# A change to a kernel

A Trainium2 kernel in raw Bass. Each change is traced through the code before it is run; then its result is given, and at the end why.

## The inputs

The reference program's inputs, by name, type and shape:

~~~text
x: float32 [8, 128, 256]
ctx_2048: float32 [8, 128, 256]
mask_Bx1x2048_fk1: float32 [8, 1, 256]
mask_BxS2_bk0: bool [8, 128]
L0_xattn_Wq: float32 [128, 128]
L0_xattn_bq: float32 [128]
L0_xattn_Wk: float32 [128, 128]
L0_xattn_bk: float32 [128]
L0_xattn_Wv: float32 [128, 128]
L0_xattn_bv: float32 [128]
L0_ffn_gate_w: float32 [256, 8]
L0_ffn_gate_b: float32 [8]
L0_ffn_w1: float32 [8, 256, 1024]
L0_ffn_b1: float32 [8, 1024]
L0_ffn_w2: float32 [8, 1024, 256]
L0_ffn_b2: float32 [8, 256]
L1_xattn_context_lens: int32 [1]
L1_xattn_Wq: float32 [256, 256]
L1_xattn_bq: float32 [256]
L1_xattn_gq: float32 [256]
L1_xattn_Wk: float32 [256, 256]
L1_xattn_bk: float32 [256]
L1_xattn_gk: float32 [256]
L1_xattn_Wv: float32 [256, 256]
L1_xattn_bv: float32 [256]
L1_xattn_Wk_img: float32 [256, 256]
L1_xattn_bk_img: float32 [256]
L1_xattn_gk_img: float32 [256]
L1_xattn_Wv_img: float32 [256, 256]
L1_xattn_bv_img: float32 [256]
L1_xattn_Wo: float32 [256, 256]
L1_xattn_bo: float32 [256]
L1_ffn_W1: float32 [1024, 256]
L1_ffn_b1: float32 [1024]
L1_ffn_W2: float32 [256, 1024]
L1_ffn_b2: float32 [256]
L1_ffn_s_act1: float32 [1]
L1_ffn_s_act2: float32 [1]
L2_xattn_Wq: float32 [256, 2048]
L2_xattn_Wk: float32 [256, 2048]
L2_xattn_Wv: float32 [256, 2048]
L2_xattn_Wo: float32 [2048, 256]
L2_ffn_W: float32 [256, 256]
L2_ffn_b: float32 [256]
L2_ffn_lora_A: float32 [8, 16, 256]
L2_ffn_lora_B: float32 [8, 256, 16]
L2_ffn_gate_w: float32 [8, 256]
L2_ffn_gate_b: float32 [8]
L3_ffn_attn_norm_w: float32 [256]
L3_ffn_q_w: float32 [2048, 256]
L3_ffn_k_w: float32 [512, 256]
L3_ffn_v_w: float32 [512, 256]
L3_ffn_o_w: float32 [256, 2048]
L3_ffn_q_norm_w: float32 [128]
L3_ffn_k_norm_w: float32 [128]
L3_ffn_ffn_norm_w: float32 [256]
L3_ffn_gate_w: float32 [8, 256]
L3_ffn_wg: float32 [8, 176, 256]
L3_ffn_wu: float32 [8, 176, 256]
L3_ffn_wd: float32 [8, 256, 176]
~~~

## The kernel

This version passes the check below. Parts that the changes do not touch are left out, as marked.

~~~python
from contextlib import ExitStack
import numpy as np
import concourse.bass as bass
from concourse import mybir
F32 = mybir.dt.float32
BF16 = mybir.dt.bfloat16
U8 = mybir.dt.uint8
U32 = mybir.dt.uint32
I32 = mybir.dt.int32
ALU = mybir.AluOpType
ACT = mybir.ActivationFunctionType
AX = mybir.AxisListType
B, T, D = 8, 128, 256
NT = B * T
KD = D // 128
# ... lines 16 to 26 left out
class Arena:
    def __init__(self, base):
        self.base, self.at = base, 0
    def view(self, shape, dtype=F32):
        n = int(np.prod(shape[1:]))
        words = {F32: n, BF16: (n + 1) // 2, U8: (n + 3) // 4}[dtype]
        assert self.at + words <= self.base.shape[1], (self.at + words, self.base.shape)
        flat = self.base[0:shape[0], self.at:self.at + words]
        self.at += words
# ... lines 36 to 44 left out
def build(nc, x, ctx, ctxT, mask, maskT, kvmask, a_wqT, a_wkT, a_wvT, a_bq, a_bk, a_bv, a_sel,
# ... lines 46 to 50 left out
    with ex:
# ... lines 52 to 55 left out
        P = ex.enter_context(nc.psum_tensor("P", [128, 8, 512], F32))
# ... lines 57 to 60 left out
        CT = sb("CT", [128, KD, NT + T])
# ... lines 62 to 80 left out
        def wait_alone(eng, signal, value):
# ... lines 82 to 84 left out
            eng.wait_ge(signal, value)
# ... lines 86 to 128 left out
        third.at = 8192
# ... lines 130 to 148 left out
        bvb = sm.view([128, 128])
        selm = sm.view([128, 4, 128])
        tmT = sm.view([128, B, 2])
        Vt = sm.view([128, 2, 128])
        negM = sm.view([128, H, 2])
        mres = sm.view([128, H, 2])
        Mp = sm.view([128, 3, H, 2], BF16)
        mTs = sm.view([96, 128], BF16)
        SCR = nc.dram_tensor("scr_qk", (B, 3, 2, 128, D), BF16, kind="Internal").ap()
        SCRE = nc.dram_tensor("scr_e", (B, 2, 18, D), BF16, kind="Internal").ap()
        SCR1 = nc.dram_tensor("scr_1", (3, H * D), BF16, kind="Internal").ap()
        (a_ld, a_msk, a_exs, a_exd, a_one, a_zero, a_qk, a_qkf, a_p, a_parts, a_scr, a_p1, a_max, a_m, a_x,
         a_mp, a_mt, a_mtc, a_mrow, a_p2, a_e, a_pv, a_cc, a_v, a_vp, a_rt, a_rz, a_o, a_ot, a_tmq) = (
            sem("a_" + n) for n in ("ld msk exs exd one zero qk qkf p parts scr p1 max m x mp mt mtc mrow p2 e "
                                    "pv cc v vp rt rz o ot tmq").split())
        a_stk = [[sem(f"a_stk{p}{half}") for half in range(2)] for p in range(3)]
        LEAD = H + 8
        STEPS = B * H + LEAD + 16
        a_ldv, a_qb, a_ve, a_ab, a_free = map(sem, ("a_ldv", "a_qb", "a_ve", "a_ab", "a_free"))
# ... lines 168 to 179 stand in the diff
        def key_take(act, p):
            act.wait_ge(k_pe, p + 1)
            if p >= 4:
                act.wait_ge(k_st[p % 4], 16 * (p // 4))
            act.activation(k_out[p % 4], P[:, key_bank(p), :], ACT.Copy).then_inc(k_ev, 1)
        def key_store(act, p):
            g, r, j = key_place(p)
# ... lines 187 to 196 stand in the diff
            mask_row = mask.rearrange("b d -> (b d)").rearrange("(a n) -> a n", a=1)
            TMf = TM.rearrange("p b d -> p (b d)")
            sp.dma_start(msk8, mask).then_inc(a_msk, 16)
            sp.dma_start(X[:, 0:2, :], x_cbt[:, 0:2, :]).then_inc(a_msk, 16)
            for dst, src in ((wqT, a_wqT), (wkT, a_wkT), (bqk[:, 0:1], a_bq), (bqk[:, 1:2], a_bk),
                             (CX[:, 0:2, :], ctx_cbt[:, 0:2, :]), (TMf[:, 0:2 * D], rows(mask_row[:, 0:2 * D]))):
                sp.dma_start(dst, src).then_inc(a_ld, 16)
            sp.dma_start(X[:, 2:4, :], x_cbt[:, 2:4, :]).then_inc(ld_x, 16)
            ctx_t = ctxT.rearrange("(k p) n -> p k n", p=128)
            sp.dma_start(CT[:, :, 0:512], ctx_t[:, :, 0:512]).then_inc(k_w[0], 16)
            key_weights(sp, 0)
            sp.dma_start(CT[:, :, 512:NT], ctx_t[:, :, 512:NT]).then_inc(k_ct, 16)
            sp.dma_start(idf[:, :], ident).then_inc(ld_id, 16)
            sp.dma_start(CX[:, 2:4, :], ctx_cbt[:, 2:4, :]).then_inc(ld_c, 16)
            for dst, src in ((wvT, a_wvT), (bvb, rows(a_bv)), (tmT, maskT)):
                sp.dma_start(dst, src).then_inc(a_ldv, 16)
        def s0_behind(sp, n):
            TMf = TM.rearrange("p b d -> p (b d)")
            if n == 1:
# ... lines 216 to 258 left out
            for n in range(1, B):
                if 3 <= n + 1 < B:
                    s0_stack(sp, n + 1, 1)
                if n + 2 < B:
                    split_out(n + 2)
                    s0_stack(sp, n + 2, 0)
        DRAIN = B * H - LEAD + 2
        def second_bank(i):
            return 2 + i % 2 if i < DRAIN else (2, 3, 0, 1)[i % 4]
        def s0_pe(pe):
            def project(n):
                pe.wait_ge(xn_ready, n + 1)
                if n == 0:
                    pe.wait_ge(a_ld, 96)
                else:
                    pe.wait_ge(a_qb, n)
                if n == 2:
                    pe.wait_ge(ld_c, 16)
# ... lines 277 to 283 stand in the diff
                if n == 0:
                    pe.wait_ge(a_ldv, 48)
                else:
                    pe.wait_ge(a_mtc, n)
                for c in range(2):
                    v = pe.matmul(P[:, 6, c * 128:c * 128 + 128], CX[:, n, c * 128:c * 128 + 128], wvT,
                                  start=True, stop=True)
                v.then_inc(a_v, 1)
            def scores(n, h):
                if h % 8 == 0:
                    pe.wait_ge(a_stk[n % 3][h // 8], 128 * (n // 3) + 128)
                if n > 0 or h > 1:
                    pe.wait_ge(a_max, H * n + h - 1)
                for c in range(2):
                    t = pe.matmul(P[:, h % 2, c * D:c * D + D], QS[n % 3][0:90, h, c * 128:c * 128 + 128],
                                  KS[n % 3][0:90, h, :], start=True, stop=True)
                t.then_inc(a_p1, 1)
            def turned(n, h):
# ... lines 302 to 306 left out
                if i < 2:
                    pe.wait_ge(k_ev, K1 - 1 + i)
                if i >= DRAIN + 2:
                    pe.wait_ge(a_e, i - 3)
                elif i >= DRAIN:
                    pe.wait_ge(a_max, H * B)
                elif i >= 2:
                    pe.wait_ge(a_e, i - 1)
                for c in range(2):
                    t = pe.matmul(P[:, second_bank(i), c * D:c * D + D], KS[n % 3][0:93, h, c * 128:c * 128 + 128],
                                  QS[n % 3][0:93, h, :], start=True, stop=True)
                t.then_inc(a_p2, 1)
            def weigh(n, q):
                if q == 0:
                    pe.wait_ge(a_vp, n + 1)
                    if n > 0:
                        pe.wait_ge(a_ab, n)
                pe.wait_ge(a_e, H * n + 4 * q + 4)
                s = q // 2
# ... lines 326 to 332 stand in the diff
                        t = pe.matmul(P[32 * r:32 * r + 32, bank, s * D:s * D + D], VP[n % 2][:, c, h, :],
                                      ER[:, h % 8, c, :], start=(q % 2 == 0 and c == 0),
                                      stop=(q % 2 == 1 and c == 1))
                t.then_inc(a_pv, 1)
            def place(n):
                pe.wait_ge(a_ab, n + 1)
                if n == 0:
                    pe.wait_ge(a_ldm, 32)
                if n > 0:
                    pe.wait_ge(a_o, n)
                for what in range(2):
                    for s in range(2):
                        t = pe.matmul(P[:, 7, what * D:what * D + D], selm[:, 2 * what + s, :], AB[:, s, :],
                                      start=(s == 0), stop=(s == 1))
                t.then_inc(a_ot, 1)
            def place_last(s):
                pe.wait_ge(a_ab, B + s)
                if s == 0:
                    pe.wait_ge(a_o, B - 1)
                    pe.wait_ge(a_mtc, B)
                for what, bank in enumerate((7, 6)):
                    t = pe.matmul(P[:, bank, 0:D], selm[:, 2 * what + s, :], AB[:, s, :], start=(s == 0), stop=(s == 1))
                if s == 1:
                    t.then_inc(a_ot, 1)
            def turn_maxima(n):
                if n == 0:
                    pe.wait_ge(cst_v, 1)
                pe.wait_ge(a_mp, n + 1)
# ... lines 361 to 386 stand in the diff
                    scores(n, h)
                m, g = divmod(step - LEAD, H)
# ... lines 389 to 400 stand in the diff
                    values(n)
                if h == 2 and 0 < n <= B:
                    turn_maxima(n - 1)
                if g in (5, 9, 13) and 0 <= m < B:
                    weigh(m, g // 4 - 1)
                if g == 1 and 0 < m <= B:
                    weigh(m - 1, 3)
                if g == 3 and 0 < m < B:
                    place(m - 1)
                if (m, g) == (B - 1, 15):
                    place_last(0)
            place_last(1)
        def s0_masks(dve):
            dve.tensor_scalar(exr[:, 0], msk8, -NEG, None, ALU.mult).then_inc(a_exs, 1)
            dve.tensor_scalar(exr[:, 1], msk8, NEG, -NEG, ALU.mult, ALU.add).then_inc(a_exs, 1)
            dve.tensor_scalar(exr[:, 2], msk8, -1.0, 1.0, ALU.mult, ALU.add).then_inc(a_exs, 1)
            k9 = exk.rearrange("b (w i j) t -> b w i j t", w=2, i=3)
            q9 = exq.rearrange("b (w i j) t -> b w i j t", w=2, i=3)
# ... lines 419 to 440 left out
        def s0_dve(dve):
            def finish(m, h):
# ... lines 443 to 446 left out
                elif h == 3:
# ... lines 448 to 451 left out
                elif h == 4:
                    dve.wait_ge(a_o, m + 1)
                    dve.tensor_tensor(X[:, m, :], X[:, m, :], Ya, ALU.add).then_inc(a_x, 1)
                elif h == 5:
                    dve.wait_ge(a_x, m + 1)
                    dve.bn_stats(lstat[:, 0, :], X[:, m, :]).then_inc(ln_st, 1)
                elif h == 6:
                    dve.wait_ge(ln_st, call + 1)
                    dve.bn_aggr(lmv[:, 0, :], lstat[:, 0, :]).then_inc(ln_mv, 1)
                elif h == 7:
                    dve.wait_ge(ln_mv, call + 1)
                    dve.tensor_scalar(lve[:, 0, :], lmv[:, 0, 1:2], EPS_LN, None, ALU.add).then_inc(ln_ve, 1)
                elif h == 10:
# ... lines 465 to 503 left out
        def s0_act(act):
# ... lines 505 to 529 left out
            key_take(act, 0)
            key_store(act, 0)
            act.dma_start(X[:, 4:8, :], x.rearrange("b c t -> c b t")[:, 4:8, :]).then_inc(ld_x2, 16)
            key_take(act, 1)
            key_store(act, 1)
            key_weights(act, 1)
            act.wait_ge(a_exd, 32)
            for p in range(2, K0):
                if p in (2, 4):
                    s0_extra(act, 0, p // 2 - 1)
                key_take(act, p)
                key_store(act, p)
# ... lines 542 to 553 left out
                if s == 0:
                    act.wait_ge(a_ot, B - 1)
                act.activation(AB[:, s, :], P[:, 4 + s, s * D:s * D + D], ACT.Copy).then_inc(a_ab, 1)
            for step in range(STEPS):
                n, h = divmod(step, H)
                m, g = divmod(step - LEAD, H)
                if 0 <= m < B:
                    i = H * m + g
                    act.wait_ge(a_p2, i + 1)
                    if i >= 8:
                        act.wait_ge(a_pv, (i - 8) // 4 + 1)
                    act.activation(ER[:, g % 8], P[:, second_bank(i), :].rearrange("p (c t) -> p c t", c=2),
                                   ACT.Exp).then_inc(a_e, 1)
                if step < LEAD and step % 2:
                    key_take(act, K0 + step // 2)
                    key_store(act, K0 + step // 2)
                if h == 3 and n + 2 < B:
                    queries_keys(n + 2)
                if h == 4 and 0 < n <= B:
# ... lines 573 to 584 stand in the diff
                    take_last(0)
            take_last(1)
            act.wait_ge(a_x, B - 1)
            act.wait_ge(a_ot, B)
            act.activation(Ya, P[:, 7, 0:D], ACT.Copy).then_inc(a_ab, 1)
        def s0_pool(pool):
            def split(n):
                pool.wait_ge(a_qb, n + 1)
                if n == 0:
                    pool.wait_ge(a_ld, 96)
                else:
                    pool.wait_ge(a_scr, 16 * n)
                if n == 2:
                    pool.wait_ge(a_ldm, 16)
                pool.tensor_tensor(qkf, qkb, TM[:, n:n + 1, :].broadcast_to([128, 2, D]), ALU.mult).then_inc(a_qkf, 1)
                pool.wait_ge(a_qkf, n + 1)
                pool.tensor_copy(parts[:, 0], qkf).then_inc(a_p, 1)
                pool.wait_ge(a_p, 3 * n + 1)
                pool.tensor_tensor(qkr, qkf, parts[:, 0], ALU.subtract).then_inc(a_p, 1)
# ... lines 604 to 705 left out
        def gate_steps(dve, at):
            k = [at]
# ... lines 708 to 757 left out
        def s1_sp(sp):
            def weights1(j, e):
                sp.dma_start(w1x[j % 3], b_w1[bass.ds(e, 1)].rearrange("a p n -> p (a n)")).then_inc(b_w[j % 3], 16)
            def weights2(j, e):
                sp.dma_start(w2x[j % 3], b_w2[bass.ds(e, 1)].rearrange("a p (f d) -> p (a f) d", f=FC)).then_inc(
                    b_w[j % 3], 16)
            sp.wait_ge(cst_p, 5)
            sp.wait_ge(b_pos, POS0 + 8)
            for j in range(NB):
                e = sp.value_load(eb[0:1, j:j + 1], min_val=0, max_val=NE - 1)
                if j >= 3:
                    sp.wait_ge(b_h, FC * (j - 2))
                weights1(j, e)
                if j == 1:
                    sp.wait_ge(b_xg[0], 16)
                if j >= 3:
                    sp.wait_ge(b_dn, B + j - 2)
                weights2(j, e)
                if j == 6:
# ... lines 777 to 783 stand in the diff
            for b in range(B):
                sp.dma_start(G2[:, b], YD[0:2 * NT, :].rearrange("(w b p) d -> b p w d", w=2, p=128)[b]).then_inc(
                    b_ga[b // 2][0], 16)
        def experts(eng, body):
            with eng.Fori(0, 3) as i:
                body(i, False)
            body(3, True)
        def ranks_pe(pe, done):
            seen = sel.rearrange("p b e -> p (b e)")
            pe.matmul(P[:, 7, 0:B * NE], upper, seen, start=True, stop=False)
            for b in range(B - 1):
                pe.matmul(P[:, 7, NE * b + NE:B * NE].rearrange("p (b e) -> p b e", e=NE), ones_b,
                          sel[:, b:b + 1, :].broadcast_to([128, B - 1 - b, NE]), start=False, stop=(b == B - 2))
            for b in range(B):
                m = pe.matmul(P[:, 6, 0:NE], ones_b, sel[:, b, :], start=(b == 0), stop=(b == B - 1))
            m.then_inc(done, 1)
        def slots_pe(pe, done):
            for i in range(2 * B):
                m = pe.matmul(P[:, 1, 0:3 * NB], inlane[:, i, :], inblock[:, i].rearrange("p c j -> p (c j)"),
                              start=(i == 0), stop=(i == 2 * B - 1))
            m.then_inc(done, 1)
# ... lines 805 to 810 stand in the diff
            pe.wait_ge(g_step, 14)
            for b in range(B):
                m = pe.transpose(P[0:NE, 5 - b // 4, b % 4 * T:b % 4 * T + T], comb[:, b, :], idf[:, :])
# ... lines 814 to 819 stand in the diff
            for b in range(4):
                bias(b)
            pe.wait_ge(cst_p, 5)
            pe.wait_ge(b_pos, POS0 + 13)
            slots_pe(pe, b_rank)
            for b in range(4, B):
                bias(b)
            def turn(j):
                pe.wait_ge(b_xg[j % 4], 16 * (j // 4) + 16)
                if j >= 2:
                    pe.wait_ge(b_xt, XT0 + j - 1)
                for k in range(KD):
                    m = pe.transpose(P[:, 4 + j % 2, k * 128:k * 128 + 128], xg[j % 4][:, k * 128:k * 128 + 128], idf[:, :])
                m.then_inc(b_tr, 1)
            def up(j):
                pe.wait_ge(b_w[j % 3], 32 * (j // 3) + 32)
                pe.wait_ge(b_xt, XT0 + j + 1)
                if j >= 2:
                    pe.wait_ge(b_h, FC * (j - 1))
                for f in range(FC):
                    for k in range(KD):
                        m = pe.matmul(P[:, 2 * (j % 2) + f // 4, f % 4 * 128:f % 4 * 128 + 128],
                                      w1x[j % 3][:, k * F0 + f * 128:k * F0 + f * 128 + 128], xgT[j % 2][:, k, :],
                                      start=(k == 0), stop=(k == KD - 1))
                    m.then_inc(b_up, 1)
            def down(j):
                if j >= 2:
                    pe.wait_ge(b_y, Y0 + j - 1)
                for f in range(FC):
                    pe.wait_ge(b_h, FC * j + f + 1)
# ... lines 850 to 858 stand in the diff
                if j + 2 < NB:
                    turn(j + 2)
                if j + 1 < NB:
# ... lines 862 to 875 stand in the diff
                        act.wait_ge(b_up, FC * j + f + 4)
                    if f == 0 and j >= 2:
                        act.wait_ge(b_dn, B + j - 1)
                    act.activation(hT[j % 2][:, f, :], P[:, 2 * (j % 2) + f // 4, f % 4 * 128:f % 4 * 128 + 128],
                                   ACT.Gelu_apprx_tanh, bias=w1x[j % 3][:, 2 * F0 + f:2 * F0 + f + 1]).then_inc(b_h, 1)
        def route_dve(dve, pos, pos0, rank, rank0, loaded, at):
            k = [pos0]
            def step(ins):
                k[0] += 1
                ins.then_inc(pos, 1)
                dve.wait_ge(pos, k[0])
            def over_b(v):
                return v.rearrange("p (b a) -> p b a", a=1).broadcast_to([128, B, NE])
            def over_e(v):
                return v.rearrange("p (a e) -> p a e", a=1).broadcast_to([v.shape[0], B, NE])
            def over_j(v):
                return v.rearrange("p (i a) -> p i a", a=1).broadcast_to([128, 2 * B, NB])
            dve.wait_ge(rank, rank0 + 1)
            dve.wait_ge(loaded, at)
# ... lines 895 to 968 left out
        def first_half(dve, b):
            signal, at = b_ga[b // 2]
            dve.wait_ge(signal, at + 32)
# ... lines 972 to 983 left out
        def s1_pool(pool):
# ... lines 985 to 990 left out
            for signal in (b_sc, *b_xg):
                pool.sem_clear(signal)
# ... lines 993 to 1015 left out
        def before(n, k=1, j=None):
# ... lines 1017 to 1022 left out
        ar3.at = 2304
# ... lines 1024 to 1039 left out
        after = Arena(big3)
        after.at = ar3.at
# ... lines 1042 to 1053 left out
        (d_ld, d_st, d_q, d_up, d_h, d_hs, d_hq_, d_dn, d_yb, d_acc) = (
# ... lines 1055 to 1074 left out
        def s2_sp(sp):
# ... lines 1076 to 1080 left out
            for dst, src in ((d_w1f, d_w1.rearrange("(k p) f -> p k f", p=128)),
                             (d_w2f, d_w2.rearrange("(f p) d -> p f d", p=128)), (d_b1c, d_b1), (d_b2b, rows(d_b2)),
                             (d_sc[:, 0:1], rows(d_s1)), (d_sc[:, 1:2], rows(d_s2))):
                sp.dma_start(dst, src).then_inc(d_ld, 16)
        D_READY = 43
        def prepare(dve, j):
# ... lines 1087 to 1090 left out
            b1a, b1r, b1m, b1s = d_bs
            def step(ins, count):
                ins.then_inc(d_st, 1)
                dve.wait_ge(d_st, count)
            def limit(b, inv, a, n):
                step(ts(b, b, inv, 2.0 ** 31, ALU.mult, ALU.min), n)
                step(ts(b, b, -2.0 ** 31, None, ALU.max), n + 1)
                step(ts(a, b, -1.0, None, ALU.mult), n + 2)
                step(tt(a, a, b, ALU.max), n + 3)
            def rounded(a, r, m, n):
                step(ts(r, a, 2.0 ** 23, None, ALU.add), n)
                step(ts(r, r, 2.0 ** 23, None, ALU.subtract), n + 1)
                step(tt(r, r, a, ALU.subtract), n + 2)
                step(ts(m, a, 2.0 ** 23, None, ALU.is_lt), n + 3)
                step(tt(r, r, m, ALU.mult), n + 4)
            def signed(b, scale, r, s, n):
                step(ts(s, b, 0.0, 2.0, ALU.is_ge, ALU.mult), n)
                step(ts(s, s, -1.0, None, ALU.add), n + 1)
                step(tt(r, r, s, ALU.mult), n + 2)
# ... lines 1110 to 1121 stand in the diff
                step(dve.reciprocal(d_sc[:, 6:8], d_sc[:, 0:2]), 6)
                step(tt(d_sc[:, 8:10], d_sc[:, 0:2], d_sc[:, 2:4], ALU.mult), 7)
                step(dve.reciprocal(d_sc[:, 10:12], d_sc[:, 8:10]), 8)
                step(tt(d_sc[:, 12:13], d_sc[:, 8:9], d_sc[:, 7:8], ALU.mult), 9)
            elif j == 10:
                step(ts(w1, w1, d_sc[:, 4:5], 7.0, ALU.mult, ALU.min), 10)
            elif j == 11:
                step(ts(w1, w1, -8.0, ROUND, ALU.max, ALU.add), 11)
            elif j == 12:
                step(ts(q1, w1, ROUND, None, ALU.subtract), 12)
            elif j == 13:
                step(ts(w2, w2, d_sc[:, 5:6], 7.0, ALU.mult, ALU.min), 13)
            elif j == 14:
                step(ts(w2, w2, -8.0, ROUND, ALU.max, ALU.add), 14)
            elif j == 15:
                step(ts(q2, w2, ROUND, None, ALU.subtract), 15)
            elif j == 16:
                limit(d_b1c, d_sc[:, 10:11], b1a, 16)
            elif j == 17:
                rounded(b1a, b1r, b1m, 20)
            elif j == 18:
                signed(d_b1c, d_sc[:, 12:13], b1r, b1s, 25)
            elif j == 19:
                limit(d_b2b, d_sc[:, 11:12], b2a_, 30)
            elif j == 20:
                rounded(b2a_, b2r, b2m, 34)
            elif j == 21:
                signed(d_b2b, d_sc[:, 9:10], b2r, b2s, 39)
        QK_BANK, V_BANK = ([4 * (n == 1) + i for n in range(B)] for i in range(2))
        def s23_pe(pe):
            def project_context(n):
# ... lines 1153 to 1157 left out
                for w, dst in ((1, P[:, QK_BANK[n], D:2 * D]), (2, P[:, V_BANK[n], 0:D])):
                    for k in range(KD):
                        pe.matmul(dst, CT[:, k, n * T:n * T + T], cw[:, k, w * D:w * D + D], start=(k == 0),
# ... lines 1161 to 1233 left out
            def up(n, i):
                if i == 0:
# ... lines 1236 to 1238 left out
                    elif n > 0:
# ... lines 1240 to 1257 left out
            for w in WINDOWS:
# ... lines 1259 to 1263 left out
                if not odd:
# ... lines 1265 to 1271 left out
                    elif k == -2:
# ... lines 1273 to 1287 left out
        def s23_act(act):
# ... lines 1289 to 1316 left out
                act.activation(c_qT[n % 2].rearrange("p j t -> p (j t)"), P[:, QK_BANK[n], :], ACT.Copy).then_inc(c_qkT, 1)
            def copy_rows(k, bank):
                act.wait_ge(tb_pe, TURNED[k])
                for i, (what, n) in enumerate((("attend", k - 1), ("feed", k - 3))):
                    if (what, n) in TB23:
                        act.activation(XNT[:, :, n * T:n * T + T],
                                       P[:, bank, i * D:i * D + D].rearrange("p (k t) -> p k t", k=KD),
                                       ACT.Copy).then_inc(tb_ev, 1)
            def relu(n, i):
                act.wait_ge(d_up, 2 * n + i + 1)
                if n > 0:
                    act.wait_ge(d_hq_, 2 * n - 1 + i)
                for f in range(4):
                    t = act.activation(d_hf[:, 4 * i + f, :], P[:, FEED_BANK[n], f * T:f * T + T], ACT.Relu,
                                       bias=d_b1c[:, 4 * i + f:4 * i + f + 1], scale=d_sc[:, 12:13])
                t.then_inc(d_h, 1)
            def copy_routed(b):
                act.wait_ge(tb_pe, B + b + 1)
# ... lines 1335 to 1340 stand in the diff
                if 0 <= w < HALVES:
                    copy_probs(w)
                if 0 <= w + 1 < HALVES:
                    exps(w + 1)
                if not odd:
                    if 0 <= k + 2 < B:
                        squares(k + 2)
                else:
                    if 0 <= k - 1 < B:
                        copy_rows(k, 1)
                    if 0 <= k + 2 < B:
                        copy_qk(k + 2)
                if 0 <= k - 2 < B:
                    relu(k - 2, odd)
                if 1 <= w + 5 < B:
                    copy_routed(w + 5)
            return copy_rows, relu
        def s23_dve(dve):
# ... lines 1359 to 1537 left out
        e_kr = [big1[:, at:at + 2048].rearrange("p (g j t) -> p g j t", g=4, j=4) for at in (0, 6144)]
# ... lines 1539 to 1541 left out
        def heads3(at):
            return big3[:, at:at + 512].rearrange("p (j t) -> p j t", j=4)
# ... lines 1544 to 1565 left out
        (m_ld, m_pre, m_sc, m_a, m_b, m_max, m_exp, m_rz, m_rv, m_pn, m_tr, m_T, m_y, m_x) = (
# ... lines 1567 to 1604 left out
        k_w, CLD0, ELD0, HLD0, HLD20 = [c_ld, e_ld, h_ld, h_ld2], 32, 16, 16, 16
        k_ct, ILD0 = i_ld, 16
        k_pe, EY0 = e_y, KP
        k_ev, FEX0 = f_ex, KP
# ... lines 1609 to 1634 left out
        def s4_sp(sp):
            sp.wait_ge(xn_ready, 3 * B)
            for signal in k_st:
                sp.wait_ge(signal, 16 * KP // 4)
# ... lines 1639 to 1672 left out
        def s47_pe(pe, last_rows):
# ... lines 1674 to 1683 left out
            def values4(m):
# ... lines 1685 to 1687 left out
                for k in range(KD):
                    t = pe.matmul(P[:, 2, :], CT[:, k, b * T:b * T + T], e_wvs[:, g, k, :], start=(k == 0),
# ... lines 1690 to 1738 left out
            def second(G):
# ... lines 1740 to 1747 left out
                elif row_at(G, 7) is not None:
# ... lines 1749 to 1753 left out
                elif row_at(G, 8) is not None:
# ... lines 1755 to 1758 left out
                elif row_at(G, 10) is not None:
# ... lines 1760 to 1763 left out
            def third(G):
# ... lines 1765 to 1773 left out
                elif row_at(G, 7) is not None:
# ... lines 1775 to 1777 left out
                elif row_at(G, 8) is not None:
                    b = row_at(G, 8)
                    pe.wait_ge(tb_ev, TB_AT["memory", b])
                    for k in range(KD):
                        t = pe.matmul(P[:, 6, 0:T], XNT[:, k, b * T:b * T + T], CT[:, k, b * T:b * T + T],
                                      start=(k == 0), stop=(k == KD - 1))
                    t.then_inc(m_sc, 1)
                elif row_at(G, 10) is not None:
                    b = row_at(G, 10)
                    pe.wait_ge(m_T, b + 1)
                    pe.matmul(P[:, 6, 0:D], m_pt, CX[:, b, :], start=True, stop=True).then_inc(m_y, 1)
# ... lines 1789 to 1976 left out
        def s47_act(act, last_rows):
# ... lines 1978 to 2014 left out
                if row_at(G, 11) is not None:
                    b = row_at(G, 11)
                    act.wait_ge(xn_ready, XN_AT["memory", b])
                    if b >= 2:
                        act.wait_ge(tb_pe, TB_AT["grouped", b - 2])
                    act.activation(H2[b % 2], XN[:, b, :], ACT.Square, accum_out=h_ss[:, b:b + 1]).then_inc(h_s0, 1)
            def second(G):
                if row_at(G, 5) is not None:
                    copy_rows("lora", row_at(G, 5))
                elif row_at(G, 7) is not None:
                    b = row_at(G, 7)
                    act.wait_ge(f_t, b + 1)
                    if b > 0:
                        act.wait_ge(f_y, b)
                    act.activation(f_xaT, P[:, 6, 0:128], ACT.Copy).then_inc(f_T, 1)
                elif row_at(G, 8) is not None:
                    copy_rows("memory", row_at(G, 8))
                elif row_at(G, 10) is not None:
# ... lines 2033 to 2039 stand in the diff
                    t = act.activation(junk[:, j, :], P[:, bank, j * T:j * T + T], ACT.Square, accum_out=out[:, j:j + 1])
                t.then_inc(done, 1)
            def query_squares(m):
                act.wait_ge(h_pq, m + 1)
                if m > 0:
                    act.wait_ge(h_qss, m)
                if m >= 4:
                    act.wait_ge(h_rqs, m - 3)
                squares(0, h_jq, h_qs[:, m % 4, :], h_qss)
            def key_squares(b):
                act.wait_ge(h_pkv, 2 * b + 1)
                if b > 0:
                    act.wait_ge(h_rks, b)
                if b > 1:
                    act.wait_ge(h_yss, b - 1)
                squares(1, h_jk, h_ks, h_kss)
            def copy_keys(b):
                act.wait_ge(h_kt, b + 1)
# ... lines 2058 to 2137 left out
        def s47_dve(dve, last_rows):
# ... lines 2139 to 2216 left out
            def early(G):
                for what, at in (("full", 5), ("lora", 8), ("memory", 11)):
                    if row_at(G, at) is not None:
                        b = row_at(G, at)
# ... lines 2221 to 2224 left out
            def middle(G):
                if row_at(G, 6) is not None:
                    weights(row_at(G, 6))
                elif row_at(G, 9) is not None:
# ... lines 2229 to 2240 left out
            def late(G):
# ... lines 2242 to 2251 left out
                    dve.tensor_tensor(LG[:, b, :], P[:, 6, D + 128:NF], f_bs[:, D + 128:NF], ALU.add).then_inc(f_one, 1)
                    dve.wait_ge(f_one, b + 1)
                    dve.tensor_tensor(X[:, b, :], X[:, b, :], f_tmp, ALU.add).then_inc(f_x1, 1)
                if row_at(G, 7) is not None:
                    b = row_at(G, 7)
                    dve.wait_ge(f_y, b + 1)
                    dve.wait_ge(f_x1, b + 1)
                    dve.tensor_tensor(X[:, b, :], X[:, b, :], P[:, 6, 0:D], ALU.add).then_inc(f_x2, 1)
                    means("lora", b, (f_x2, b + 1))
                if row_at(G, 8) is not None:
                    b = row_at(G, 8)
                    dve.wait_ge(m_sc, b + 1)
                    if b > 0:
                        dve.wait_ge(m_exp, b)
                    dve.scalar_tensor_tensor(out=m_s, in0=P[:, 6, 0:T], scalar=1.0 / 16.0,
                                             in1=m_mul[:, b * T:b * T + T], op0=ALU.mult, op1=ALU.mult).then_inc(m_a, 1)
                    dve.wait_ge(m_a, b + 1)
                    dve.tensor_tensor(m_s, m_s, m_add[:, b * T:b * T + T], ALU.add).then_inc(m_b, 1)
                    dve.wait_ge(m_b, b + 1)
# ... lines 2271 to 2277 stand in the diff
                src = P[:, bank, :].rearrange("p (j d) -> p j d", j=4)
                dve.tensor_tensor(h_t1, src, C.rearrange("p (a d) -> p a d", a=1).broadcast_to([128, 4, 128]), ALU.mult)
                for a in (0, 64):
                    t = dve.tensor_tensor(h_t2[:, :, a:a + 64], src[:, :, 64 - a:128 - a],
                                          S[:, a:a + 64].rearrange("p (a d) -> p a d", a=1).broadcast_to([128, 4, 64]),
                                          ALU.mult)
                t.then_inc(done, 1)
            def rotate_queries(m):
                dve.wait_ge(h_qss, m + 1)
                dve.wait_ge(h_krd, 1 + max(m - 1, 0) // 4)
                if m > 0:
                    dve.wait_ge(h_qrd, m)
                rotate(0, h_Cq, h_Sq, h_r1)
                dve.wait_ge(h_r1, m + 1)
                if m >= 2:
                    dve.wait_ge(h_qt, m - 1)
                dve.tensor_tensor(h_qr[m % 2], h_t1, h_t2, ALU.add).then_inc(h_qrd, 1)
            def rotate_keys(b):
# ... lines 2296 to 2406 left out
        def s47_pool(pool):
# ... lines 2408 to 2415 left out
            def variance(G):
                for what, at in (("full", 4), ("memory", 10), ("lora", 7)):
                    if row_at(G, at) is not None:
                        i = LN_AT[what, row_at(G, at)]
# ... lines 2420 to 2455 left out
                if m + 3 < NM:
                    query_rms(m + 3)
                if b > 0 and g == 0:
                    out_rms(b - 1)
                if b + 1 < B and g == 0:
                    key_rms(b + 1)
                variance(NM + m)
            out_rms(B - 1)
        NW = 6
        ir1 = Arena(big1)
        ir1.at = 4096
        i_w1 = [ir1.view([128, KD, 2 * I3]) for _ in range(NW)]
        i_w2 = [ir1.view([IC, 2, D]) for _ in range(NW)]
        i_si, i_hs = ([ir1.view([128, I3]) for _ in range(2)] for _ in range(2))
        i_hT = [ir1.view([IC, 2, 128]) for _ in range(2)]
        i_xg = xg + [ir1.view([128, D]) for _ in range(6)]
        i_gs = sm.view([128, KD, NE])
        i_w = [sem("i_w0"), sem("i_w1"), i_z] + b_w
# ... lines 2474 to 2480 stand in the diff
        i_th, ITH0 = b_cT, 1
        i_pos, IPOS0 = d_hs, 2 * B
        i_y, IY0 = d_yb, B
# ... lines 2484 to 2490 stand in the diff
                             i_wgu[bass.ds(e, 1)].rearrange("a p n -> p (a n)")).then_inc(i_w[j % NW], 16)
            def weights2(j, e):
                sp.dma_start(i_w2[j % NW].rearrange("p c d -> p (c d)"),
                             i_wd[bass.ds(e, 1)].rearrange("a p n -> p (a n)")).then_inc(i_w[j % NW], 16)
            sp.dma_start(i_gs, i_gate.rearrange("(k p) e -> p k e", p=128)).then_inc(i_ld, 16)
            for b in range(B):
                sp.wait_ge(xn_ready, 8 * B + b + 1)
                sp.dma_start(XD[128 * b:128 * b + 128, :], XN[:, b, :]).then_inc(i_xd, 16)
            sp.dma_start(part, b_part).then_inc(m_ld, 16)
            sp.dma_start(steps, rows(b_steps)).then_inc(m_ld, 16)
            sp.wait_ge(cst_p, 6)
            sp.wait_ge(i_pos, IPOS0 + 8)
            for j in range(NB):
                e = sp.value_load(eb[0:1, j:j + 1], min_val=0, max_val=NE - 1)
                if j == 3:
                    sp.wait_ge(i_xs[1], IXS0[1] + 16)
                if j >= NW:
                    sp.wait_ge(i_up, j - NW + 1)
# ... lines 2509 to 2520 left out
        def s8_pe(pe):
# ... lines 2522 to 2538 left out
            def up(j):
                pe.wait_ge(i_w[j % NW], IW0[j % NW] + 32 * (j // NW) + 32)
# ... lines 2541 to 2600 left out
        def s8_dve(dve):
# ... lines 2602 to 2635 left out
            for b in range(B):
                signal, at = b_ga[b // 2]
                dve.wait_ge(signal, at + 64)
# ... lines 2639 to 2643 left out
        def s8_pool(pool):
# ... lines 2645 to 2650 left out
            for signal in i_xs[4:]:
                pool.sem_clear(signal)
            pool.memset(sealed, 0.0).then_inc(cst_p, 1)
            pool.wait_ge(i_pos, IPOS0 + 16)
            pool.wait_ge(i_xd, IXD0 + 16 * B)
# ... lines 2656 to 2696 left out
        def _(dve):
# ... lines 2698 to 2710 left out
            dve.memset(CT[:, :, NT:], 0.0)
# ... lines 2712 to 2792 left out
~~~

## The check

Each version is built for the chip and then run in the instruction-level simulator with its race detector on. The run must end, and the outputs must be finite and agree with the reference within bounds. A version can fail by a data race, a semaphore race, a deadlock, NaN or inf, wrong values, a read of memory that it has not written, or a refusal by the build. The simulator fills memory that was never written with NaN and refuses most reads of bytes that still belong to an earlier tile.

## Change 1, to the kernel above

~~~diff
--- before.py
+++ after.py
@@ -168,12 +168,12 @@
         k_wts = big1[:, 12288:16384].rearrange("p (g k n) -> p g k n", g=4, k=KD)
         k_out = [XNT[:, s // 2, 512 * (s % 2):512 * (s % 2) + 512] for s in range(4)]
         KEYS = nc.dram_tensor("keys_t", (B, 128, 4, 4, T), F32, kind="Internal").ap()
-        KP, K0, K1 = 32, 8, 20
+        KP, K0, K1, K2 = 32, 8, 20, 26
         def key_place(p):
             g, rest = divmod(p, 8)
             return g, rest // 4, rest % 4
         def key_bank(p):
-            return 2 + p % 2 if p < K1 else 5
+            return 2 + p % 2 if p < K1 else 5 if p < K2 else (2, 3, 0, 0, 7, 6)[p - K2]
         def key_weights(eng, g):
             eng.dma_start(k_wts[:, g], e_wk.rearrange("(k p) n -> p k n", p=128)[:, :, 512 * g:512 * g + 512]
                           ).then_inc(k_w[g], 16)
@@ -187,10 +187,27 @@
             act.wait_ge(k_ev, p + 1)
             act.dma_start(KEYS[4 * r:4 * r + 4, :, g, j].rearrange("b p t -> p b t"),
                           k_out[p % 4].rearrange("p (b t) -> p b t", b=4)).then_inc(k_st[p % 4], 16)
+        def key_part(pe, p, lo, hi):
+            g, r, j = key_place(p)
+            if lo == 0:
+                if p % 8 == 0:
+                    pe.wait_ge(k_w[g], 32 if g == 0 else 16)
+                if p == 4:
+                    pe.wait_ge(k_ct, 16)
+                if K1 <= p < K2:
+                    pe.wait_ge(k_ev, p)
+                elif 2 <= p < K1:
+                    pe.wait_ge(k_ev, p - 1)
+                elif p == K2 + 3:
+                    pe.wait_ge(k_ev, p)
+            for k in range(KD):
+                t = pe.matmul(P[:, key_bank(p), lo:hi], k_wts[:, g, k, 128 * j:128 * j + 128],
+                              CT[:, k, 512 * r + lo:512 * r + hi], start=(k == 0), stop=(k == KD - 1))
+            if hi == 512:
+                t.then_inc(k_pe, 1)
         def late_pair(n, h):
-            if 2 <= n < B and h in (5, 8, 11, 14):
-                at = (5, 8, 11, 14).index(h)
-                return K1 + 2 * (n - 2) + at // 2, at % 2
+            if 2 <= n < B and h in (5, 10):
+                return K1 + n - 2, h // 10
             return None
         def s0_loads(sp):
             x_cbt, ctx_cbt = x.rearrange("b c t -> c b t"), ctx.rearrange("b c t -> c b t")
@@ -277,7 +294,7 @@
                 if n == 4:
                     pe.wait_ge(ld_c2, 16)
                 if n >= 5:
-                    pe.wait_ge(k_ev, K1 + 2 * (n - 4))
+                    pe.wait_ge(k_ev, K1 + n - 4)
                 pe.matmul(P[:, 5, 0:D], wqT, XN[:, n, :], start=True, stop=True)
                 pe.matmul(P[:, 5, D:2 * D], wkT, CX[:, n, :], start=True, stop=True).then_inc(a_qk, 1)
             def values(n):
@@ -326,7 +343,7 @@
                 bank = 5 if s and n == B - 1 else 4
                 if bank == 5 and q == 2:
                     pe.wait_ge(a_qb, B)
-                    pe.wait_ge(k_ev, KP)
+                    pe.wait_ge(k_ev, K2)
                 for c in range(2):
                     for r in range(4):
                         h = 4 * q + r
@@ -361,26 +378,10 @@
                 pe.wait_ge(a_ve, n + 1)
                 pe.transpose(P[0:96, 6, 0:64].bitcast(BF16),
                              Mp.rearrange("p i h c -> p (i h c)"), idb[:, :]).then_inc(a_mt, 1)
-            def key_part(p, lo, hi):
-                g, r, j = key_place(p)
-                if lo == 0:
-                    if p % 8 == 0:
-                        pe.wait_ge(k_w[g], 32 if g == 0 else 16)
-                    if p == 4:
-                        pe.wait_ge(k_ct, 16)
-                    if p >= K1:
-                        pe.wait_ge(k_ev, p)
-                    elif p >= 2:
-                        pe.wait_ge(k_ev, p - 1)
-                for k in range(KD):
-                    t = pe.matmul(P[:, key_bank(p), lo:hi], k_wts[:, g, k, 128 * j:128 * j + 128],
-                                  CT[:, k, 512 * r + lo:512 * r + hi], start=(k == 0), stop=(k == KD - 1))
-                if hi == 512:
-                    t.then_inc(k_pe, 1)
             project(0)
             project(1)
             for p in range(K0):
-                key_part(p, 0, 512)
+                key_part(pe, p, 0, 512)
             for step in range(STEPS):
                 n, h = divmod(step, H)
                 if n < B:
@@ -389,12 +390,12 @@
                 if 0 <= m < B:
                     turned(m, g)
                 if step < LEAD:
-                    key_part(K0 + step // 2, D * (step % 2), D * (step % 2) + D)
+                    key_part(pe, K0 + step // 2, D * (step % 2), D * (step % 2) + D)
                 if late_pair(n, h) is not None:
                     p, u = late_pair(n, h)
                     if n + 2 < B and h == 5:
                         pe.wait_ge(a_qb, n + 3)
-                    key_part(p, D * u, D * u + D)
+                    key_part(pe, p, D * u, D * u + D)
                 if h == 2 and n + 2 < B:
                     project(n + 2)
                 if h == 6 and n < B:
@@ -573,12 +574,10 @@
                     max_rows(n - 1)
                 if h == 7 and n < B:
                     values(n)
-                if 2 <= n < B and h in (9, 15):
-                    key_take(act, late_pair(n, h - 1)[0])
                 if 2 <= n < B and h == 11:
-                    key_store(act, late_pair(n, 8)[0])
-                if 3 <= n <= B and h == 1:
-                    key_store(act, late_pair(n - 1, 14)[0])
+                    key_take(act, late_pair(n, 10)[0])
+                if 2 <= n < B and h == 13:
+                    key_store(act, late_pair(n, 10)[0])
                 if g == 2 and 0 < m < B:
                     take_sums(m - 1)
                 if (m, g) == (B - 1, 11):
@@ -777,7 +776,7 @@
                     sp.wait_ge(d_st, 2)
                     sp.dma_start(SCRM, d_am).then_inc(d_ld, 16)
                 if j == 7:
-                    sp.wait_ge(d_ld, DLD0 + 112)
+                    sp.wait_ge(d_ld, 112)
                     sp.dma_start(d_all, rows(SCRM.rearrange("p a -> (p a)").rearrange("(o n) -> o n", o=1))).then_inc(d_ld, 16)
             sp.wait_ge(b_sc, 16 * NB)
             sp.wait_ge(b_dn, B + NB)
@@ -805,6 +804,8 @@
         BIAS = (4, 5, 2, 3)
         def s1_pe(pe):
             rows_logits_pe(pe, 1, gw, (b_ld, 80), b_lt)
+            for p in range(K2, K2 + 3):
+                key_part(pe, p, 0, 512)
             pe.wait_ge(g_step, 7)
             pe.wait_ge(cst_p, 4)
             ranks_pe(pe, b_rank)
@@ -814,6 +815,8 @@
             m.then_inc(b_cT, 1)
             def bias(b):
                 at = (b % 2) * D
+                if b == 4:
+                    pe.wait_ge(k_ev, K2 + 3)
                 pe.matmul(P[:, BIAS[b // 2], at:at + D], combT[:, b * T:b * T + T], b2w, start=True,
                           stop=True).then_inc(b_dn, 1)
             pe.wait_ge(b_cTs, 1)
@@ -850,9 +853,12 @@
                     m = pe.matmul(P[:, 6 + j % 2, 0:D], hT[j % 2][:, f, :], w2x[j % 3][:, f, :],
                                   start=(f == 0), stop=(f == FC - 1))
                 m.then_inc(b_dn, 1)
+            for p in range(K2 + 3, KP):
+                key_part(pe, p, 0, 512)
             pe.wait_ge(b_acc, 4)
             turn(0)
             turn(1)
+            pe.wait_ge(k_ev, KP)
             up(0)
             pe.wait_ge(b_acc, B)
             for j in range(NB):
@@ -862,14 +868,20 @@
                     up(j + 1)
                 down(j)
         def s1_act(act):
-            for signal in k_st:
-                act.wait_ge(signal, 16 * KP // 4)
+            for i in range(4):
+                act.wait_ge(k_st[i], 16 * len(range(i, K2, 4)))
             transposes_act(act, 1)
             gates_act(act, 0)
+            for p in range(K2, K2 + 3):
+                key_take(act, p)
+                key_store(act, p)
             act.wait_ge(b_cT, 1)
             for half in range(2):
                 t = act.activation(combT[:, 512 * half:512 * half + 512], P[0:NE, 5 - half, :], ACT.Copy)
             t.then_inc(b_cTs, 1)
+            for p in range(K2 + 3, KP):
+                key_take(act, p)
+                key_store(act, p)
             for j in range(NB):
                 for f in range(FC):
                     if f % 4 == 0:
@@ -1110,12 +1122,12 @@
                 step(tt(b, b, r, ALU.add), n + 3)
                 step(ts(b, b, scale, None, ALU.mult), n + 4)
             if j == 2:
-                dve.wait_ge(d_ld, DLD0 + 96)
+                dve.wait_ge(d_ld, 96)
                 step(dve.tensor_reduce(d_am[:, 0:1], w1, AX.X, ALU.max, apply_absolute_value=True), 1)
             elif j == 3:
                 step(dve.tensor_reduce(d_am[:, 1:2], w2, AX.X, ALU.max, apply_absolute_value=True), 2)
             elif j == 9:
-                dve.wait_ge(d_ld, DLD0 + 128)
+                dve.wait_ge(d_ld, 128)
                 step(dve.tensor_reduce(d_sc[:, 14:16], d_all.rearrange("p (n a) -> p a n", a=2), AX.X, ALU.max), 3)
                 step(ts(d_sc[:, 2:4], d_sc[:, 14:16], 1.0 / 7.0, None, ALU.mult), 4)
                 step(dve.reciprocal(d_sc[:, 4:6], d_sc[:, 2:4]), 5)
@@ -1335,6 +1347,8 @@
                 act.activation(XNT[:, :, b * T:b * T + T], P[:, 7, 0:D].rearrange("p (k t) -> p k t", k=KD),
                                ACT.Copy).then_inc(tb_ev, 1)
             act.wait_ge(d_st, D_READY)
+            for signal in k_st:
+                act.wait_ge(signal, 16 * KP // 4)
             copy_routed(0)
             for w in WINDOWS:
                 k, odd = divmod(w, 2)
@@ -2033,7 +2047,7 @@
                     b = row_at(G, 10)
                     act.wait_ge(m_tr, b + 1)
                     if b > 0:
-                        act.wait_ge(m_y, b)
+                        act.wait_ge(m_y, MY0 + b)
                     act.activation(m_pt, P[:, 6, 0:T], ACT.Copy).then_inc(m_T, 1)
             def squares(bank, junk, out, done):
                 for j in range(4):
@@ -2271,7 +2285,7 @@
                     dve.tensor_reduce(m_mx, m_s, AX.X, ALU.max, negate=True).then_inc(m_max, 1)
                 if row_at(G, 10) is not None:
                     b = row_at(G, 10)
-                    dve.wait_ge(m_y, b + 1)
+                    dve.wait_ge(m_y, MY0 + b + 1)
                     dve.tensor_tensor(X[:, b, :], X[:, b, :], P[:, 6, 0:D], ALU.add).then_inc(m_x, 1)
                     means("memory", b, (m_x, b + 1))
             def rotate(bank, C, S, done):
@@ -2474,7 +2488,7 @@
         IW0 = [16 * KP // 4] * 3 + [32 * len(range(u, NB, 3)) for u in range(3)]
         i_xs = b_xg + [a_stk[2][0], a_stk[2][1], e_max, e_bias, e_rz, e_pn]
         NG = len(i_xg)
-        k_st, DLD0 = i_w[:3] + [d_ld], 16 * KP // 4
+        k_st, MY0 = i_w[:3] + [m_y], 16 * KP // 4
         IXS0 = [16 * len(range(u, NB, 4)) for u in range(4)] + [0] * 6
         i_rank, IRANK0 = b_lg, 0
         i_tr, ITR0 = b_lt, 1
@@ -2484,7 +2498,7 @@
         i_xt, IXT0 = d_acc, B
         i_hc, IHC0 = e_PT, NM
         i_add, IADD0 = b_acc, 3 * B
-        i_xd, IXD0 = d_ld, DLD0 + 128
+        i_xd, IXD0 = d_ld, 128
         def s8_sp(sp):
             def weights1(j, e):
                 sp.dma_start(i_w1[j % NW].rearrange("p k n -> p (k n)"),
~~~

### Trace

1. Hunks in order.
- `K2 = 26`; `key_bank` gives p 26..31 the banks 2, 3, 0, 0, 7, 6.
- `key_part` moves up and takes `pe`. The late keys shrink to one per n, at h 5 and 10.
- `project` waits `K1 + n - 4`; the last `weigh` waits `k_ev` at K2.
- The call sites follow; ACT takes at h 11 and stores at h 13.
- `d_ld` waits lose DLD0 (112; later 96 and 128).
- `s1_pe` runs p 26..28 after the logits and 29..31 after the biases, with waits at `bias(4)` and before `up(0)`.
- `s1_act` waits partial `k_st` counts and takes the six keys.
- `s23_act` waits the full `k_st`.
- `m_y` waits gain MY0; `k_st[3]` becomes `m_y`; `IXD0` becomes 128.

2. Are all keys produced once and in order? Before the loop p is 0..7. Steps 0..23 give 8 + step // 2, so 8..19. n = 2..7 gives K1 + n - 2 = 20..25. The halves are h // 10 = 0 at h 5 and 1 at h 10, columns 0:256 and 256:512. Stage 1 gives 26, 27, 28, then 29, 30, 31. That is 32 increments of `k_pe` and 32 of `k_ev`, so the `EY0` and `FEX0` bases of KP still hold.

3. Bank 5 in stage 0. First trip: n = 2, h = 2 runs `project(4)`; h = 5 waits `a_qb` 5 and `k_ev` 20, and keys 0..19 are taken by then. The second half at h = 10 has `start=True`, which clears bits and not data (the Trainium skill, PSUM page), and the first half is already complete. Key 20 is taken at ACT h 11. `project(5)` at n = 3 waits `k_ev` 21, exactly that take. Middle: `project(7)` at n = 5 waits 23, key 22 from n = 4. Last: key 25 is taken at step 123; `weigh(7, 2)` at step 149 waits 26. The bank is guarded on every trip.

4. Can the new placement of takes cycle? ACT at step 16n + 11 needs PE through h 10. PE at that step needs `a_e` of i - 1, which ACT issues in the preceding step. The `k_ev >= p` wait at h 5 needs a take from the previous n. No cycle. The take of key 20 needs `k_st[0] >= 80`, the stores of 0, 4, 8, 12 and 16, all issued.

5. Partial counts in `s1_act`. Slot 0 has p 0, 4, .., 24, seven stores, 112. Slot 1 has 1..25, seven, 112. Slots 2 and 3 have six each, 96. These are all the stores issued before stage 1, so each full count means landed data. Only then does `transposes_act` overwrite the part of XNT that `k_out` fills (4 slots of 512 over [2, 1024]).

6. Does the take of 26 overwrite XNT while the logits matmuls still read it? It waits `k_pe` 27. That matmul sits after `rows_logits_pe`, and matmuls complete in program order (the Trainium skill, TensorE page). The logits reads are done. The helper body is left out.

7. Stage 1 slot waits: 26 needs `k_st[2]` 96, 27 needs `k_st[3]` 96, 28 needs `k_st[0]` 112, 29 needs `k_st[1]` 112, 30 needs `k_st[2]` 112 (store 26 landed), 31 needs `k_st[3]` 112 (store 27). All can be met, one store in flight per slot. Final value 8 × 16 = 128, as `s23_act` and `s4_sp` expect.

8. Stage 1 banks.
- Keys 26, 27, 28 in banks 2, 3, 0: the last stage 0 content is exponents i = 124, 125, 126, consumed long before. Whether `rows_logits_pe` holds live logits in one of these banks stands in left-out lines. The row transposes must be evacuated before the logits can read XNT.
- `bias(4)` to `bias(7)` write banks 2 and 3: `k_ev` 29 covers keys 26..28.
- Key 29 in bank 0 waits `k_ev` at p = 29, so key 28 is evacuated. `slots_pe` uses bank 1.
- Keys 30 and 31 in banks 7 and 6 have no wait of their own. Do the ranks still sit there? PE already passed `b_pos, POS0 + 13`. Slots depend on the rank and count results, and `route_dve` waits on each step in turn, so reading them belongs to the steps before; the body is left out.
- `up(0)` (banks 0, 1) and `down(0)` (bank 6) follow `wait_ge(k_ev, KP)`.
- Turns use banks 4 and 5, guarded by `b_acc`.

9. Deadlock in stage 1? PE issues 26..28 without waits. ACT passes `gates_act` on the logits and the gate steps, takes 26..28, then waits `b_cT`. PE reaches `b_cT` through `g_step`, which does not need the takes. `b_cTs` follows; PE runs `bias(0..3)`, the slots, then `bias(4)` with `k_ev` 29 already reached. ACT takes 29..31 before its Gelu loop; PE issues them before `up(0)`. The order is consistent.

10. Operands during the moved matmuls. CT keeps the context: `project_context` and the memory stage read it later. Key weights of p 26..31 lie in `k_wts[:, 3]`, big1 columns 15360 to 16383. Does a stage 1 buffer lie there? `weights1(0)` may land after `POS0 + 8`, while 29..31 may still be running, so overlap would race. The layouts of `w1x` and `w2x` are in left-out lines; no printed line puts them there.

11. The `d_ld` counts. Six preparation loads give 96, the `SCRM` store 112, the broadcast 128. Waits of 96, 112 and 128 match, and `IXD0` = 128 matches with the keys off that semaphore. `i_xd` then adds 16 per row.

12. The `m_y` counts. Eight key stores give 128 before any memory product. PE adds one per b, so ACT `MY0 + b` and DVE `MY0 + b + 1` match at b = 0 (129) and b = 7 (136). Can a DMA increment meet a product wait? `s23_act` waits 128 on every `k_st` before stage 2 copies, so no. The names MY0 and `k_st` are bound before the engine bodies run, as DLD0 was.

13. XNT after stage 1: the first printed writer is `copy_routed(0)`, immediately behind the full `k_st` waits, so the last stores have read their slots. KEYS is read after `s4_sp` waits 128 on each. Closed.

14. No fault follows from the printed lines. The riskiest new access is key 30 and 31 writing banks 7 and 6 without a wait of their own, closed by `pe.wait_ge(b_pos, POS0 + 13)`. The remaining doubt is a race on the `k_wts` region or the logits bank, which left-out layouts decide. The forecast is a pass.

Verdict before the run: it passes the check (chance of passing: 75 in 100).

### Result

The version passed the check. It also gave the right result on a Trainium2 chip.

## Why change 1 passed

A near version failed with a semaphore race:

~~~text
SemaphoreRace: Activation (I-3139) waits for semaphore $169 d_ld >= 112, which can be met by SP (I-267) (incremented it to 112) and also by Activation (I-3118) (incremented it to 208): on hardware the wait may pass after either.
~~~

From that version to this one:

~~~diff
--- before.py
+++ after.py
@@ -777,5 +777,5 @@
                     sp.dma_start(SCRM, d_am).then_inc(d_ld, 16)
                 if j == 7:
-                    sp.wait_ge(d_ld, DLD0 + 112)
+                    sp.wait_ge(d_ld, 112)
                     sp.dma_start(d_all, rows(SCRM.rearrange("p a -> (p a)").rearrange("(o n) -> o n", o=1))).then_inc(d_ld, 16)
             sp.wait_ge(b_sc, 16 * NB)
@@ -1123,10 +1123,10 @@
                 step(ts(b, b, scale, None, ALU.mult), n + 4)
             if j == 2:
-                dve.wait_ge(d_ld, DLD0 + 96)
+                dve.wait_ge(d_ld, 96)
                 step(dve.tensor_reduce(d_am[:, 0:1], w1, AX.X, ALU.max, apply_absolute_value=True), 1)
             elif j == 3:
                 step(dve.tensor_reduce(d_am[:, 1:2], w2, AX.X, ALU.max, apply_absolute_value=True), 2)
             elif j == 9:
-                dve.wait_ge(d_ld, DLD0 + 128)
+                dve.wait_ge(d_ld, 128)
                 step(dve.tensor_reduce(d_sc[:, 14:16], d_all.rearrange("p (n a) -> p a n", a=2), AX.X, ALU.max), 3)
                 step(ts(d_sc[:, 2:4], d_sc[:, 14:16], 1.0 / 7.0, None, ALU.mult), 4)
@@ -2048,5 +2048,5 @@
                     act.wait_ge(m_tr, b + 1)
                     if b > 0:
-                        act.wait_ge(m_y, b)
+                        act.wait_ge(m_y, MY0 + b)
                     act.activation(m_pt, P[:, 6, 0:T], ACT.Copy).then_inc(m_T, 1)
             def squares(bank, junk, out, done):
@@ -2286,5 +2286,5 @@
                 if row_at(G, 10) is not None:
                     b = row_at(G, 10)
-                    dve.wait_ge(m_y, b + 1)
+                    dve.wait_ge(m_y, MY0 + b + 1)
                     dve.tensor_tensor(X[:, b, :], X[:, b, :], P[:, 6, 0:D], ALU.add).then_inc(m_x, 1)
                     means("memory", b, (m_x, b + 1))
@@ -2489,5 +2489,5 @@
         i_xs = b_xg + [a_stk[2][0], a_stk[2][1], e_max, e_bias, e_rz, e_pn]
         NG = len(i_xg)
-        k_st, DLD0 = i_w[:3] + [d_ld], 16 * KP // 4
+        k_st, MY0 = i_w[:3] + [m_y], 16 * KP // 4
         IXS0 = [16 * len(range(u, NB, 4)) for u in range(4)] + [0] * 6
         i_rank, IRANK0 = b_lg, 0
@@ -2499,5 +2499,5 @@
         i_hc, IHC0 = e_PT, NM
         i_add, IADD0 = b_acc, 3 * B
-        i_xd, IXD0 = d_ld, DLD0 + 128
+        i_xd, IXD0 = d_ld, 128
         def s8_sp(sp):
             def weights1(j, e):
~~~

The weakest point is slot 3's store counter. The change moves keys 27 and 31 into stage 1, so `key_take` of key 31 waits `16 * (31 // 4)` = 112 there, meaning seven landed stores. `k_st, MY0 = i_w[:3] + [m_y], 16 * KP // 4` keeps that count pure: up to the eighth store (128) only key stores raise `m_y`. The memory products come after `s23_act` waits for 128 on every `k_st`, and their waits carry `MY0`.

The near version put slot 3 on `d_ld`, where the six preparation loads add 96. The message names Activation's `d_ld >= 112`, likely key 31's take. Six stores (96) plus one load make 112, SP's increment. Six stores plus six loads plus the store of key 27 make 208, likely I-3118. The load could therefore release the take, which overwrites `k_out[3]`, before key 27's store had finished reading it. That damage was not run.

The rule comes from the message: an increment that a wait does not count, and that could help to meet it in place of one that it counts, must be ordered after the wait or after the increments that it counts. The Trainium skill's DMA page likewise asks for one semaphore per in-flight slot. The earlier kernel also used `d_ld`, but issued all 32 keys in stage 0; what held back the loads there is likely in left-out lines. Waits of 96, 112 and 128 now count the six loads, the `SCRM` store and the broadcast alone, with no key store on `d_ld`.

The trace in hindsight. The forecast was right. Steps 11 and 12 decided it: they count `d_ld` without keys and `m_y` with eight stores before the products. Neither asks what the sharing would have done to key 31's wait; step 7 counts that wait as 112 without testing for a second producer.

Step 4 is false in one place: "needs `a_e` of i - 1, which ACT issues in the preceding step". Before `DRAIN`, count i - 1 is reached by exponent i - 2, issued two steps earlier; the no-cycle finding stands.

Steps 6, 8, 9 and 10 rested partly on left-out lines: the logits helper, the rank readers, the gate steps and the stage 1 layout. The pass settles these doubts for the simulator's checks; the chip run shows one right result, not every timing.

To carry over. When a change moves DMA stores into a later stage, list every producer of each store's semaphore active in that stage, and check that every increment that a wait on it does not count is ordered after that wait or after the increments that it counts.
